# A change to a kernel

A Trainium2 kernel in raw Bass. Each change is traced through the code before it is run; then its result is given, and at the end why.

## The inputs

From the reference program:

~~~python
kernel_name = 'mk_seq_preln_d1_jaxref_r4_d938a2'
_drawn_inputs = setup_inputs
def setup_inputs(seed: int=0):
    np.random.seed(seed)
    _w = jnp.asarray
    def _L0_attn_setup():
        import jax, jax.numpy as jnp
        import numpy as np
        H = 1024
        D = H // 4
        key = jax.random.key(seed)
        k1, k2, k3, k4, k5 = jax.random.split(key, 5)
        x = jax.random.normal(k1, (4, 1024, H), dtype=jnp.float32)
        s_in = 1.0 / np.sqrt(H)
        Wqkv = jax.random.normal(k2, (H, 3 * D), dtype=jnp.float32) * s_in
        bqkv = jax.random.normal(k3, (3 * D,), dtype=jnp.float32) * 0.01
        Wo = jax.random.normal(k4, (D, H), dtype=jnp.float32) * (1.0 / np.sqrt(D))
        bo = jax.random.normal(k5, (H,), dtype=jnp.float32) * 0.01
        return {'x': x, 'Wqkv': Wqkv, 'bqkv': bqkv, 'Wo': Wo, 'bo': bo}
    _L0_attn_in = _L0_attn_setup()
    def _L0_ffn_setup():
        import jax, jax.numpy as jnp
        import numpy as np
        HID, INT, LAT, NE, K = (1024, 2048, 512, 8, 2)
        LN_EPS = 1e-05
        def _layernorm(x, gamma, beta):
            mu = jnp.mean(x, axis=-1, keepdims=True)
            var = jnp.var(x, axis=-1, keepdims=True)
            return (x - mu) * jax.lax.rsqrt(var + LN_EPS) * gamma + beta
        key = jax.random.key(seed)
        ks = jax.random.split(key, 8)
        s = lambda d: 1.0 / np.sqrt(d)
        return {'hidden_states': jax.random.normal(ks[0], (4, 512, HID), jnp.float32), 'gate_w': jax.random.normal(ks[1], (HID, NE), jnp.float32) * s(HID), 'up_w': jax.random.normal(ks[2], (HID, INT), jnp.float32) * s(HID), 'down_w': jax.random.normal(ks[3], (INT, HID), jnp.float32) * s(INT), 'fc1_w': jax.random.normal(ks[4], (HID, LAT), jnp.float32) * s(HID), 'fc2_w': jax.random.normal(ks[5], (LAT, HID), jnp.float32) * s(LAT), 'expert_w': jax.random.normal(ks[6], (LAT, LAT), jnp.float32), 'ln_gamma': jnp.ones((HID,), jnp.float32), 'ln_beta': jnp.zeros((HID,), jnp.float32)}
    _L0_ffn_in = _L0_ffn_setup()
    _d = {'L0_attn_x': _L0_attn_in['x'], 'L0_attn_Wqkv': _L0_attn_in['Wqkv'], 'L0_attn_bqkv': _L0_attn_in['bqkv'], 'L0_attn_Wo': _L0_attn_in['Wo'], 'L0_attn_bo': _L0_attn_in['bo'], 'L0_ffn_gate_w': _L0_ffn_in['gate_w'], 'L0_ffn_up_w': _L0_ffn_in['up_w'], 'L0_ffn_down_w': _L0_ffn_in['down_w'], 'L0_ffn_fc1_w': _L0_ffn_in['fc1_w'], 'L0_ffn_fc2_w': _L0_ffn_in['fc2_w'], 'L0_ffn_expert_w': _L0_ffn_in['expert_w'], 'L0_ffn_ln_gamma': _L0_ffn_in['ln_gamma'], 'L0_ffn_ln_beta': _L0_ffn_in['ln_beta']}
    _x0 = _d['L0_attn_x']
    _d['L0_attn_x'] = jax.random.normal(jax.random.fold_in(jax.random.key(seed), 1), (2, 2048, 1024), dtype=_x0.dtype)
    del _x0
    return _d
def setup_inputs(seed=0):
    import zlib
    import numpy as np
    out = dict(_drawn_inputs(seed))
    spreads = {'L0_ffn_ln_gamma': (1.0, 0.2), 'L0_ffn_ln_beta': (0.0, 0.1)}
    factors = {'L0_attn_bqkv': 4.043, 'L0_attn_bo': 5.323}
    for name, (base, spread) in spreads.items():
        noise = np.random.default_rng([zlib.crc32(name.encode()), seed]).standard_normal(out[name].shape)
        drawn = base * np.exp(spread * noise) if base else spread * noise
        out[name] = jnp.asarray(drawn.astype(out[name].dtype))
    for name, factor in factors.items():
        out[name] = (out[name] * factor).astype(out[name].dtype)
    return out
~~~

## The kernel

This version passes the check below. Parts that the changes do not touch are left out, as marked.

~~~python
from contextlib import ExitStack
import concourse.bass as bass
from concourse import mybir
ALU = mybir.AluOpType
ACT = mybir.ActivationFunctionType
AX = mybir.AxisListType
F32 = mybir.dt.float32
F32R = mybir.dt.float32r
I32 = mybir.dt.int32
H = 1024
S = 2048
NB = 2
# ... lines 13 to 20 left out
class Line:
    def __init__(self, count):
        self.count, self.items, self.seen = count, [], {}
    def wait(self, *marks):
        for m in marks:
            if m is not None and self.seen.get(id(m[0]), 0) < m[1]:
                self.seen[id(m[0])] = m[1]
                self.items.append((None, m[0].sem, m[1]))
    def do(self, fn, *args, **kw):
        self.items.append((fn, args, kw, None, 0))
    def sig(self, fn, *args, **kw):
        self.count.n += 1
        self.items.append((fn, args, kw, self.count.sem, 1))
        return self.count, self.count.n
    def dma(self, fn, count, out, in_):
        count.n += 16
        self.items.append((fn, (out, in_), {}, count.sem, 16))
        return count, count.n
    def emit(self, eng):
        for it in self.items:
            if it[0] is None:
                eng.wait_ge(it[1], it[2])
# ... lines 43 to 46 left out
class Later:
    def __init__(self):
        self.gens = []
    def add(self, gen):
        self.gens.append(gen)
    def tick(self, n=1):
        while n and self.gens:
            n -= 1
            try:
                next(self.gens[0])
            except StopIteration:
                self.gens.pop(0)
                n += 1
    def drain(self):
        while self.gens:
            self.tick()
def layer(nc, x, wqkv, bqkv, wo, bo, gate, upw, fc1, down, expt, fc2, gamma, beta, ident_c, quad_c,
          x1d, x2d, qd, kd, vd, e2d, out):
    ctx = ExitStack()
    with ctx:
        def count(name):
            return Count(ctx.enter_context(nc.semaphore(name)))
        used = []
        def sb(name, shape, kb, dt=F32):
            used.append(name)
            return nc.alloc_sbuf_tensor_at(name, shape, dt, offset=BASE + int(kb * KB))
        pe, act, dve, pool = (Line(count(n)) for n in ("c_pe", "c_act", "c_dve", "c_pool"))
        sp = Line(None)
        V, A, G, E, D = nc.vector, nc.scalar, nc.gpsimd, nc.tensor, nc.sync.dma_start
        ps = ctx.enter_context(nc.psum_tensor("ps", [128, 8, 512], F32))
        ident = sb("ident", [128, 128], 216)
        quad = sb("quad", [128, 128], 216.5)
        bvb = sb("bvb", [128, 2, 128], 217)
# ... lines 80 to 96 left out
        rst2 = sb("rst2", [128, 8], 220.3125)
        tmp2 = sb("tmp2", [128, 8], 220.34375)
        nm2 = sb("nm2", [128, 8], 220.75)
# ... lines 100 to 108 left out
        kT = [sb("kh", [128, 4, 2, 512], 0, F32R), sb("kl", [128, 4, 2, 512], 16, F32R)]
        vv = [sb("vh", [128, 2, 16, 128], 32, F32R), sb("vl", [128, 2, 16, 128], 48, F32R)]
# ... lines 111 to 115 left out
        wh = sb("wh", [128, 8, 768], 64, F32R)
        wl = sb("wl", [128, 8, 768], 88, F32R)
        xh = sb("xh", [128, 8, 512], 112, F32R)
        xl = sb("xl", [128, 8, 512], 144, F32R)
# ... lines 120 to 126 stand in the diff
        qs = [sb("q0", [128, 2, 2, 256], 136, F32R), sb("q1", [128, 2, 2, 256], 140, F32R)]
        woh = sb("woh", [128, 2, 1024], 144, F32R)
# ... lines 129 to 147 stand in the diff
        bet = sb("bet", [128, 1024], 160)
        latT = [[sb(f"lat{k}{p}", [128, 512], 144 + 4 * k + 2 * p, F32R) for p in range(2)] for k in range(4)]
        oa = sb("oa", [128, 4, 512], 164)
        xr = [sb(f"xr{i}", [128, 1024], kb) for i, kb in enumerate((172, 176, 184, 188))]
# ... lines 152 to 155 left out
        of = out.rearrange("b s h -> (b s) h")
# ... lines 157 to 163 left out
        c_vsp = count("d_vsp")
        c_q = [count("d_q0"), count("d_q1")]
        c_kl = [count(f"d_kl{i}") for i in range(4)]
        c_vl = [count("d_vl0"), count("d_vl1")]
# ... lines 168 to 175 stand in the diff
        c_out = [count(f"d_out{i}") for i in range(4)]
        def mm3(o, ah, al, bh, bl, first, last, fin=False):
            pe.do(E.matmul, o, ah, bh, start=first, stop=False)
            pe.do(E.matmul, o, ah, bl, start=False, stop=False)
            if fin:
                return pe.sig(E.matmul, o, al, bh, start=False, stop=last)
            pe.do(E.matmul, o, al, bh, start=False, stop=last)
        def split(hi, lo, src, ready, low=None):
            act.wait(*ready)
            m = act.sig(A.copy, hi, src)
            line, eng = low or (dve, V)
            line.wait(m)
            return line.sig(eng.tensor_tensor, lo, src, hi.bitcast(F32), ALU.subtract)
# ... lines 189 to 206 left out
        later = Later()
        m_xi = [None, None]
        m_xi_free = [None, None]
        def load_xi(slot, src, *ready, g0=0, g1=16, done=None):
            sp.wait(m_xi_free[slot], *ready)
# ... lines 212 to 214 left out
        st_free = [None] * 5
        st_n = [0]
        def stage_load(stages, src, *ready, cols=1024):
            s = st_n[0] % len(stages)
            st_n[0] += 1
            sp.wait(st_free[s], *ready)
# ... lines 221 to 225 left out
        def load_f2(k, low, lo=0, hi=1024):
# ... lines 227 to 231 left out
        m_pe_slab = {}
# ... lines 233 to 244 left out
        def combine1a(m):
            pe.wait(m, m_cst, m_bank.get(6))
            return pe.sig(E.matmul, ps[:, 6, 0:32], quad[:, :], mv1[:, :, :].rearrange("p a b -> p (a b)"),
                          start=True, stop=True)
        def diff1(c, m):
            dve.wait(m)
            pv = ps[:, 6, 0:32].rearrange("p (a b) -> p a b", b=2)
            dve.wait(m_norm.get(c - 1))
# ... lines 253 to 261 left out
        m_comb = []
        def rstd1(m, m2, done):
# ... lines 264 to 266 left out
            yield from rsqrt(var1[:, :], rst1[:, :], tmp1[:, :], m, done)
        def norm1(c, g0, g1, ready):
            pool.wait(ready)
            for g in range(g0, g1):
# ... lines 271 to 277 stand in the diff
            if j == 7:
                m_xi_free[slot] = m
            return m
        def slab(n, j, hi, lo, m_turn, hold, low):
            m_xt_free[n] = split(hi[:, j, :], lo[:, j, :], XT[n][:, :], [m_turn, hold], low)
            return m_xt_free[n]
# ... lines 284 to 286 left out
        def slab1(c, j):
            low = (pool, G) if c or j else (dve, V)
            m_slab[c, j] = slab(j % 4, j, xh, xl, m_turn[c, j], m_pe_slab.get((c - 1, j)), low)
        m_bank = {}
# ... lines 291 to 306 left out
        def e2_evac(lt):
            for hh in range(2):
                bank = e2_bank[lt, hh]
                act.wait(m_e2end[lt, hh])
                m_bank[bank] = act.sig(A.copy, e2s[lt][:, 512 * hh:512 * hh + 512], ps[:, bank, :])
        def e2_store(lt):
            act.wait(m_bank[e2_bank[lt, 0]], m_bank[e2_bank[lt, 1]])
# ... lines 314 to 316 left out
        on_dve, on_pool = (dve, V), (pool, G)
# ... lines 318 to 337 left out
        m_cst = sp.dma(D, c_cst, bias[:, :], bqkv)
# ... lines 339 to 349 left out
        def load_w(part, half, low):
# ... lines 351 to 356 left out
            def rest():
                line, eng = low
                line.wait(ma)
# ... lines 360 to 364 left out
        done = []
# ... lines 366 to 369 left out
        pe.wait(m_comb[0])
# ... lines 371 to 375 left out
        for g in range(16):
            xg = XI[0][:, g, :]
            line, eng = on_pool if g in (1, 3, 5, 7, 9, 11, 13) else on_dve
            line.wait(done[0])
# ... lines 380 to 389 left out
        m_vfree = [None, None]
# ... lines 391 to 415 left out
        def qload(C, *ready):
            qc = 8 * order[C // 8] + C % 8
            sp.wait(m_qdone[qc], *ready)
            m_q[C] = sp.dma(D, c_q[C % 2], qs[C % 2][:, :, :, :].rearrange("p l d c -> p (l d c)").bitcast(F32),
                            qd[qc].rearrange("p l d c -> p (l d c)"))
        order = [1, 0]
        m_kt = {}
        m_vt = [None, None]
# ... lines 424 to 433 stand in the diff
        m_rinv = {}
        m_x1st, m_x2st = {}, {}
        m_x2w = {}
        m_pvend = {}
        m_wodone = {}
        def tok(g):
            return 2048 * order[g // 16] + 128 * (g % 16)
        def xload(C):
            for i in range(2):
                g = 2 * C + i
                sp.wait(m_stt.get(g - 2))
# ... lines 445 to 468 stand in the diff
            dve.sig(V.tensor_scalar, nm2[:, 0:2], mv2[:, :, 0], -1.0, None, ALU.mult)
            yield
            m = dve.sig(V.tensor_scalar, var2[:, 0:2], mv2[:, :, 1], EPS, None, ALU.add)
            yield
            done = []
# ... lines 474 to 484 stand in the diff
            C, i = divmod(g, 2)
            if kb == 0:
                pe.wait(m_q[C])
            pe.wait(m_kt[kb], m_sfree.get((g - 1, kb)))
            q, cols = qs[C % 2], slice(128 * i, 128 * i + 128)
            for d in range(2):
                m = mm3(ps[:, kb, :], q[:, 0, d, cols], q[:, 1, d, cols], kT[0][:, kb, d, :], kT[1][:, kb, d, :],
                        d == 0, d == 1, fin=d == 1)
            m_s[g, kb] = m
            dve.wait(m, m_nm.get(g - 1))
            m_mx[kb] = dve.sig(V.reduce_max, mx[:, kb:kb + 1], ps[:, kb, :], AX.X)
            later.tick()
# ... lines 497 to 524 stand in the diff
                                                    accum_out=rs[:, kb:kb + 1])
        def sums(g):
            dve.wait(m_exp[g])
            m_rsr[g] = dve.sig(V.reduce_sum, rs[:, 4:5], rs[:, 0:4], AX.X)
            dve.wait(m_rsr[g], m_stt.get(g - 8))
            m_rinv[g] = dve.sig(V.reciprocal, rinv[:, g % 8:g % 8 + 1], rs[:, 4:5])
# ... lines 531 to 602 stand in the diff
            later.tick()
            dve.wait(mf)
            m_st2[i] = dve.sig(V.bn_stats, st2[:, i, hh, :], x1t[i][:, cols])
            return mf
        r1 = {c: [] for c in range(9)}
        for c in range(8):
            b, kb = divmod(c, 4)
            prep = prep1(c + 1) if c + 1 < 8 else iter([None] * 8)
            m_ct = [None] * 4
            for j in range(8):
                pe.wait(m_slab[c, j])
                for ct in range(4):
                    if j == 0:
                        pe.wait(m_qkfree[ct], m_bank.get(ct))
                    cols = slice(256 + 128 * ct, 384 + 128 * ct)
# ... lines 618 to 635 left out
                    m_e2_out = m_e2s[3]
                if c == 0 and j in (3, 4):
                    load_w(0, j - 3, on_pool)()
                if c == 7 and j == 0:
# ... lines 640 to 645 stand in the diff
                next(prep)
# ... lines 647 to 655 stand in the diff
                    hi, lo = kT[0][:, kb, d, :], kT[1][:, kb, d, :]
                    src, tgt = ps[:, ct, :], bias[:, ct:ct + 1]
                    act.wait(m_ksp.get(c - 4))
                    if c == 0:
                        act.wait(m_e2_out)
                else:
                    hi = qst[:, :, 0, d, :]
                    lo = qst[:, :, 1, d, :]
                    src, tgt = ps[:, ct, :].rearrange("p (c t) -> p c t", c=2), bias[:, ct:ct + 1]
                    act.wait(m_qsp)
                act.wait(m_ct[ct])
                ma = act.sig(A.activation, hi, src, ACT.Identity, bias=tgt, scale=1.0)
                dve.wait(ma)
# ... lines 669 to 679 left out
            for t in range(4):
                bank = 4 + t % 2
                pe.wait(m_vfree[t % 2], m_bank[bank])
# ... lines 683 to 695 left out
                pv = ps[:, bank, 0:256].rearrange("p (d c) -> p d c", d=2)
                act.wait(m, m_vsp.get(c - 4))
                if c == 0:
                    act.wait(m_e2_out)
# ... lines 700 to 712 stand in the diff
                    m_vsp[c] = sp.dma(D, c_vsp, vd[p].rearrange("d p k c -> p d k c")[:, :, 4 * kb:4 * kb + 4, :],
                                      vv[p][:, :, 4 * kb:4 * kb + 4, :].bitcast(F32))
        NBK = 8
        PER = 40
        def rows(n):
# ... lines 718 to 721 left out
        m_x2 = {}
        m_fc1_end = {}
        m_lgd = {}
        m_logit = {}
# ... lines 726 to 738 stand in the diff
            for e in range(lo, hi):
                g, x = divmod(e, 8)
                dve.wait(m_junk[e % 2])
                m_logit[n] = m_junk[e % 2] = dve.sig(
# ... lines 743 to 776 left out
                return down[p, k]
            return e2d[p, k - 8].rearrange("p a b -> p (a b)")
        def fetch(K):
            if K < NBK * PER:
# ... lines 781 to 798 stand in the diff
                                            low)
        m_hfree = [None] * 16
        m_h = {}
        m_lat = {}
        m_rl = [None, None]
# ... lines 804 to 808 left out
        def tail(n, base):
# ... lines 810 to 818 left out
            m_nm = dve.sig(V.tensor_scalar, nm3[:, 0:4], mv3[:, :, 0], -1.0, None, ALU.mult)
            m3 = dve.sig(V.tensor_scalar, var3[:, 0:4], mv3[:, :, 1], EPS, None, ALU.add)
            done = []
# ... lines 822 to 824 left out
            for t0 in (0, 2):
                ms = {}
                for hh in range(2):
                    cols = slice(512 * hh, 512 * hh + 512)
                    for t in (t0, t0 + 1):
                        dve.wait(done[0], m_gb, ms.get(t))
# ... lines 831 to 843 left out
        def last_tail(n, base, ts):
# ... lines 845 to 859 left out
            for hh in range(2):
                z, src, cols = half(t1, hh)
                act.wait(m_nm, m_first_down)
                ma = act.sig(A.activation, z, src, ACT.Identity, bias=nm3[:, t1:t1 + 1], scale=1.0)
                pool.wait(ma, m_gb)
                mz[t1, hh] = pool.sig(G.tensor_tensor, z, z, gam[:, cols], ALU.mult)
            done = []
            for i, _ in enumerate(rsqrt(var3[:, two], rst3[:, two], tmp3[:, two], m3, done)):
                if i in (2, 6):
                    hh = i // 6
                    z, src, cols = half(t0, hh)
# ... lines 871 to 873 left out
            for t, hh in ((t0, 0), (t0, 1), (t1, 0), (t1, 1)):
                z, _, cols = half(t, hh)
                if (t, hh) == (t0, 1):
                    act.wait(mz[t, hh], done[0])
                    ma = act.sig(A.activation, z, z, ACT.Copy, scale=rst3[:, t:t + 1])
                    pool.wait(ma, m_xbt[n, t])
                    m = pool.sig(G.tensor_tensor, xr[t][:, cols], z, xr[t][:, cols], ALU.add)
                else:
                    dve.wait(mz[t, hh], done[0], m_xbt[n, t])
# ... lines 883 to 886 left out
        def start_gate():
            sp.wait(m_pvend[14, 1])
            for i in range(4):
                m = sp.dma(D, c_gate, gateb[32 * i:32 * i + 32, :, :],
# ... lines 891 to 978 stand in the diff
            p, kk = divmod(K % PER - 20, 10)
            wv = [w[:, :].rearrange("p (a c) -> p a c", a=2) for w in ring[K % 3]]
            ends = {}
            for a in range(2):
                src = hT[2 * kk + a] if kk < 8 else latT[2 * (kk - 8) + a]
                for t in ts:
                    pe.wait(m_h[n, 2 * kk + a])
                    if kk == 0 and a == 0:
                        pe.wait(m_upfree[t] if p == 0 else m_hifree[t])
                    ends[t] = mm3(ps[:, 4 * p + t, :], src[0][:, 128 * t:128 * t + 128],
                                  src[1][:, 128 * t:128 * t + 128], wv[0][:, a, :], wv[1][:, a, :],
# ... lines 990 to 996 stand in the diff
                K = PER * n + k
                pe.wait(rdy[K])
                wh_, wl_ = ring[K % 3]
                if k < 20:
                    bank = k % 4 if k < 16 else 4 + k - 16
                    if k < 16:
                        pe.wait(m_upfree[bank])
                    else:
                        pe.wait(m_hifree[bank - 4])
                    wv = [w[:, :].rearrange("p (j c) -> p j c", j=8) for w in (wh_, wl_)]
                    for j in range(8):
                        pe.wait(m_x2[n, j])
                        m = mm3(ps[:, bank, :], wv[0][:, j, :], wv[1][:, j, :], x2h[:, j, :], x2l[:, j, :],
                                j == 0, j == 7, fin=j == 7)
                    fre[K] = m
                    src = ps[:, bank, :]
                    if k == 19:
# ... lines 1014 to 1020 stand in the diff
                        fetch(K + 6)
                        dve.wait(ma)
                        md = dve.sig(V.tensor_tensor, r[:, :], r[:, :], r[:, :], ALU.mult)
                        dst = hT[k]
                        hold = m_hfree[k]
                    else:
                        dve.wait(m, m_sbc[n], m_rl[k % 2])
# ... lines 1028 to 1032 left out
                        hold = m_end[n - 1, 1][3] if n else None
                    act.wait(md, hold)
                    ma = act.sig(A.copy, dst[0][:, :], r[:, :])
                    dve.wait(ma)
                    m_rl[k % 2] = m_h[n, k] = dve.sig(V.tensor_tensor, dst[1][:, :], r[:, :], dst[0][:, :].bitcast(F32),
                                                      ALU.subtract)
                else:
                    p, kk = divmod(k - 20, 10)
                    if n == NBK - 1 and k >= 37:
                        if k == 37:
                            for ts in ((0, 1), (2, 3)):
                                for i in range(3):
                                    pe.wait(rdy[K + i])
# ... lines 1046 to 1060 left out
                    if p == 0 and kk == 9:
                        for t in range(4):
                            act.wait(ends[t], m_oa.get(n - 1))
                            ma = act.sig(A.copy, oa[:, t, :], ps[:, t, :])
                            m_upfree[t] = ma
                            dve.wait(ma)
# ... lines 1067 to 1074 left out
                if k == (15 if n == 0 else 8):
                    later.drain()
# ... lines 1077 to 1079 left out
                if k == 15:
                    later.drain()
                if k == 20 and n + 1 < NBK:
                    load_x2(n + 1)
                if k in (21, 24, 27, 30):
                    t = (k - 21) // 3
                    sp.wait(m_out.get((n - 1, t)))
                    if n == 0:
                        sp.wait(*m_x1st.values(), *m_x2st.values())
# ... lines 1089 to 1117 left out
def kernel(**inputs):
# ... lines 1119 to 1147 left out
    for name, a in lay.items():
        a = _np.ascontiguousarray(a)
        arrays[f"in_{name}_dram"] = a
        args.append(nc.dram_tensor(f"in_{name}_dram", a.shape, _mybir.dt.from_np(a.dtype), kind="ExternalInput").ap())
    f32 = _mybir.dt.float32
    for name, shape in (("x1d", (4096, 1024)), ("x2d", (4096, 1024)), ("qd", (16, 128, 2, 2, 256)),
                        ("kd", (2, 4, 128, 1024)), ("vd", (2, 2, 128, 16, 128)), ("e2d", (2, 2, 128, 2, 512))):
        args.append(nc.dram_tensor(name, shape, f32, kind="Internal").ap())
    args.append(nc.dram_tensor("out_0_dram", v["L0_attn_x"].shape, f32, kind="ExternalOutput").ap())
# ... lines 1157 to 1159 left out
~~~

## The check

Each version is built for the chip and then run in the instruction-level simulator with its race detector on. The run must end, and the outputs must be finite and agree with the reference within bounds. A version can fail by a data race, a semaphore race, a deadlock, NaN or inf, wrong values, a read of memory that it has not written, or a refusal by the build. The simulator fills memory that was never written with NaN and refuses most reads of bytes that still belong to an earlier tile.

## Change 1, to the kernel above

~~~diff
--- before.py
+++ after.py
@@ -120,7 +120,7 @@
         qst = sb("qst", [128, 2, 2, 2, 256], 160, F32R)
         XI = [sb("xi0", [128, 16, 256], 192), sb("xi1", [128, 16, 256], 172)]
         XT = [sb("xt0", [128, 512], 208), sb("xt1", [128, 512], 210), sb("xt2", [128, 512], 168),
-              sb("xt3", [128, 512], 170), sb("xt4", [128, 512], 212), sb("xt5", [128, 512], 214)]
+              sb("xt3", [128, 512], 170)] + [sb(f"xt{4 + i}", [128, 512], 180 + 2 * i) for i in range(4)]
         stageA = [sb(f"sta{i}", [128, 1024], kb) for i, kb in enumerate((128, 132, 212, 136, 140))]
         pt = [[sb(f"pt{b}{p}", [128, 16, 256], 64 + 32 * b + 16 * p, F32R) for p in range(2)] for b in range(2)]
         prob = sb("prob", [128, 2048], 128)
@@ -129,19 +129,25 @@
         wol = sb("wol", [128, 2, 1024], 152, F32R)
         aT = [sb("ath", [128, 2, 256], 160, F32R), sb("atl", [128, 2, 256], 162, F32R)]
         xt = [sb("x0", [128, 1024], 164), sb("x1", [128, 1024], 168)]
-        x1s = [[sb("x10", [128, 1024], 172), sb("x11", [128, 1024], 176)],
-               [sb("x12", [128, 1024], 192), sb("x13", [128, 1024], 196)]]
-        x2s = [[sb("x20", [128, 1024], 180), sb("x21", [128, 1024], 184)],
-               [sb("x22", [128, 1024], 200), sb("x23", [128, 1024], 204)]]
+        x1t = [sb("x10", [128, 1024], 172), sb("x11", [128, 1024], 176)]
+        pturn = sb("pturn", [128, 2048], 180)
+        pland = [sb("pland0", [128, 2048], 208), sb("pland1", [128, 2048], 200), sb("pland2", [128, 2048], 136)]
+        x2t = [sb("x20", [128, 1024], 192), sb("x21", [128, 1024], 196)]
+        x2c = sb("x2c", [128, 16, 256], 96)
+        x2e = [sb("x2e0", [128, 1024], 80), sb("x2e1", [128, 1024], 92)]
+        x2n = {13: [x2c[:, 0:8, 128:256], x2c[:, 8:16, 128:256]]}
+        for C in range(16):
+            if C != 13:
+                x2n[C] = [t[:, :] for t in (x2t if C < 13 else x2e if C == 14 else xt)]
         bob = sb("bob", [128, 1024], 188)
-        wos = sb("wos", [128, 2, 1024], 208)
+        wos = sb("wos", [128, 2, 1024], 192)
         x2h = sb("x2h", [128, 8, 512], 0, F32R)
         x2l = sb("x2l", [128, 8, 512], 16, F32R)
         hT = [[sb(f"h{k}{p}", [128, 512], (32 if k < 8 else 64) + 4 * k + 2 * p, F32R) for p in range(2)]
               for k in range(16)]
         ring = [[sb(f"w{i}{p}", [128, 1024], kb + 4 * p, F32R) for p in range(2)]
                 for i, kb in enumerate((128, 64, 72))]
-        stageF = [sb("stf0", [128, 1024], 136), sb("stf1", [128, 1024], 140), sb("stf2", [128, 1024], 212)]
+        stageF = [sb("stf0", [128, 1024], 212), sb("stf1", [128, 1024], 136), sb("stf2", [128, 1024], 140)]
         relu = [sb("relu0", [128, 512], 80), sb("relu1", [128, 512], 82)]
         gateb = sb("gateb", [128, 8, 256], 84)
         gam = sb("gam", [128, 1024], 92)
@@ -168,8 +174,9 @@
         c_wo = count("d_wo")
         c_bo = count("d_bo")
         c_x = [count("d_x0"), count("d_x1")]
-        c_x1 = [[count(f"d_x1{k}{i}") for i in range(2)] for k in range(2)]
-        c_x2 = [[count(f"d_x2{k}{i}") for i in range(2)] for k in range(2)]
+        c_x1 = [count("d_x10"), count("d_x11")]
+        c_x2 = [count("d_x20"), count("d_x21")]
+        c_sh = count("d_sh")
         c_gate = count("d_gate")
         c_gb = count("d_gb")
         c_xr = [count(f"d_xr{i}") for i in range(4)]
@@ -271,7 +278,7 @@
                 xg = XI[c % 2][:, g, :]
                 m_norm[c] = pool.sig(G.tensor_scalar, xg, xg, nmean1[:, g:g + 1], rst1[:, g:g + 1],
                                      ALU.add, ALU.mult)
-        m_xt_free = [None] * 6
+        m_xt_free = [None] * 8
         def turn(slot, j, n, *ready):
             dve.wait(*ready, m_xt_free[n])
             m = dve.sig(V.transpose, XT[n][:, :].rearrange("p (g b) -> p g b", b=32), XI[slot][:, :, 32 * j:32 * j + 32])
@@ -424,10 +431,8 @@
         m_s = {}
         m_sfree = {}
         m_exp = {}
-        m_tr = {}
         m_pt = {}
-        m_tfree = [None, None]
-        m_pvfree = m_wfree = m_bob = None
+        m_pvfree = m_bob = None
         m_at = None
         m_xb, m_xload = {}, {}
         m_stt = {}
@@ -445,24 +450,27 @@
                 if C == 0:
                     sp.wait(m_qsp, m_xi_free[1], m_xt_free[2], m_xt_free[3])
                 m_xload[g] = sp.dma(D, c_x[i], xt[i][:, :], xf[tok(g):tok(g) + 128, :])
-        def xadd(C, line=pool, eng=G):
+        def xadd(C):
             for i in range(2):
                 g = 2 * C + i
-                line.wait(m_xload[g], m_bob)
-                m_xb[g] = line.sig(eng.tensor_tensor, xt[i][:, :], xt[i][:, :], bob[:, :], ALU.add)
-        def x1x2(C):
-            k = C % 2 if C < 11 else 0
-            return x1s[k], x2s[k], k
-        def last_x1x2(C, marks, i):
-            c = [c for c in range(C) if x1x2(c)[2] == x1x2(C)[2]]
-            return marks[2 * c[-1] + i] if c else None
-        def ln2(C):
-            x1t, x2t, k = x1x2(C)
-            dve.wait(m_st2[1], m_st2[0])
+                dve.wait(m_xload[g], m_bob)
+                m_xb[g] = dve.sig(V.tensor_tensor, xt[i][:, :], xt[i][:, :], bob[:, :], ALU.add)
+        def cut(C, a):
+            return a.rearrange("p (k c) -> p k c", c=128) if C == 13 else a
+        def store1(C):
             for i in range(2):
                 g = 2 * C + i
                 sp.wait(m_stt[g])
-                m_x1st[g] = sp.dma(D, c_x1[k][i], x1d[tok(g):tok(g) + 128, :], x1t[i][:, :])
+                m_x1st[g] = sp.dma(D, c_x1[i], x1d[tok(g):tok(g) + 128, :], x1t[i][:, :])
+        def store2(C, i):
+            g = 2 * C + i
+            sp.wait(m_x2w[g])
+            m_x2st[g] = sp.dma(D, c_x2[i], cut(C, x2d[tok(g):tok(g) + 128, :]), x2n[C][i])
+        def ln2(C):
+            dve.wait(m_st2[1], m_st2[0])
+            if C != 6:
+                store1(C)
+            for i in range(2):
                 m = dve.sig(V.bn_aggr, mv2[:, i, :], st2[:, i, :, :].rearrange("p a b -> p (a b)"))
                 yield
             dve.wait(m, m_x2w.get(2 * C - 1))
@@ -474,11 +482,13 @@
             yield from rsqrt(var2[:, 0:2], rst2[:, 0:2], tmp2[:, 0:2], m, done)
             for i in range(2):
                 g = 2 * C + i
-                pool.wait(done[0], m_stt[g], last_x1x2(C, m_x2st, i))
-                m_x2w[g] = pool.sig(G.tensor_scalar, x2t[i][:, :], x1t[i][:, :], nm2[:, i:i + 1], rst2[:, i:i + 1],
+                pool.wait(done[0], m_stt[g], m_x2st.get(g - 2))
+                if C == 14:
+                    pool.wait(m_pvend[14, 1])
+                m_x2w[g] = pool.sig(G.tensor_scalar, x2n[C][i], cut(C, x1t[i][:, :]), nm2[:, i:i + 1], rst2[:, i:i + 1],
                                     ALU.add, ALU.mult)
-                sp.wait(m_x2w[g])
-                m_x2st[g] = sp.dma(D, c_x2[k][i], x2d[tok(g):tok(g) + 128, :], x2t[i][:, :])
+                if C not in (5, 6):
+                    store2(C, i)
                 yield
         m_st2 = [None, None]
         def s_unit(g, kb):
@@ -497,28 +507,34 @@
         m_mx = [None] * 4
         m_nm = {}
         m_rsr = {}
-        def t_unit(g, u):
+        m_turnp, m_shuf = {}, {}
+        def land(g):
+            return g % 2 if g < 31 else 2
+        def turn_p(g, kb):
+            dve.wait(m_sfree[g, kb], m_shuf.get(g - 1))
+            m_turnp[g] = dve.sig(V.transpose,
+                                 pturn[:, :].rearrange("p (k s b) -> p s k b", k=4, b=32)[:, 4 * kb:4 * kb + 4],
+                                 prob[:, 512 * kb:512 * kb + 512].rearrange("q (s a k) -> q s k a", k=4, a=32))
+        def shuffle(g):
+            sp.wait(m_turnp[g], *[m_pt[h, u] for h in (g - 1, g - 2) if h >= 0 and land(h) == land(g) for u in range(4)])
+            if g == 0:
+                sp.wait(m_xt_free[0], m_xt_free[1], st_free[2])
+            for i in range(4):
+                m_shuf[g] = sp.dma(D, c_sh, pland[land(g)][:, 512 * i:512 * i + 512], pturn[32 * i:32 * i + 32, :])
+        def pt_unit(g, u, low=None):
             C, i = divmod(g, 2)
-            bank = 4 + u % 2
-            pe.wait(m_exp[g], m_tfree[u % 2], m_cst)
-            for r in range(4):
-                k = 4 * u + r
-                op = pe.sig if r == 3 else pe.do
-                m = op(E.transpose, ps[:, bank, 128 * r:128 * r + 128], prob[:, 128 * k:128 * k + 128], ident[:, :])
-            m_tr[g] = m
-            src = ps[:, bank, :].rearrange("p (k c) -> p k c", k=4)
-            hi, lo = (pt[C % 2][p][:, 4 * u:4 * u + 4, 128 * i:128 * i + 128] for p in range(2))
-            act.wait(m, m_pvend.get((C - 2, 1)))
-            ma = act.sig(A.copy, hi, src)
-            dve.wait(ma)
-            m_tfree[u % 2] = m_pt[g, u] = dve.sig(V.tensor_tensor, lo, src, hi.bitcast(F32), ALU.subtract)
-            later.tick()
+            src = pland[land(g)][:, :].rearrange("p (i s b) -> p s i b", i=4, b=32)[:, 4 * u:4 * u + 4]
+            hi, lo = (pt[C % 2][p][:, 4 * u:4 * u + 4, 128 * i:128 * i + 128].rearrange("p s (i b) -> p s i b", b=32)
+                      for p in range(2))
+            m_pt[g, u] = split(hi, lo, src, [m_shuf[g], m_pvend.get((C - 2, 1)), m_pe_slab[7, 7]] +
+                                             ([m_x2st[26], m_x2st[27]] if g == 31 else []),
+                                             low or on_pool)
         def softmax(g):
             dve.wait(*m_mx, m_exp.get(g - 1))
             m = dve.sig(V.reduce_max, nm[:, 4:5], mx[:, 0:4], AX.X)
             dve.wait(m)
             m_nm[g] = dve.sig(V.tensor_scalar, nm[:, 0:1], nm[:, 4:5], -1.0 / 16, None, ALU.mult)
-            act.wait(m_nm[g], m_tr.get(g - 1), m_rsr.get(g - 1))
+            act.wait(m_nm[g], m_turnp.get(g - 1), m_rsr.get(g - 1))
             for kb in range(4):
                 m_exp[g] = m_sfree[g, kb] = act.sig(A.activation, prob[:, 512 * kb:512 * kb + 512], ps[:, kb, :],
                                                     ACT.Exp, bias=nm[:, 0:1], scale=1.0 / 16,
@@ -531,72 +547,90 @@
         def pv_part(C, d, u):
             src = pt[C % 2]
             if u == 0:
-                pe.wait(m_wfree if d else m_pvfree, m_vt[d])
+                pe.wait(m_wofree[2] if d else m_pvfree, m_vt[d])
             pe.wait(m_pt[2 * C, u], m_pt[2 * C + 1, u])
             for k in range(4 * u, 4 * u + 4):
                 m = mm3(ps[:, 6 + d, 0:256], vv[0][:, d, k, :], vv[1][:, d, k, :], src[0][:, k, :],
                         src[1][:, k, :], k == 0, k == 15, fin=k == 15)
             if u == 3:
                 m_pvend[C, d] = m
+        def load_k(kb):
+            sp.wait(m_s[15, kb])
+            for p in range(2):
+                m_kt[kb] = sp.dma(D, c_kl[kb], kT[p][:, kb, :, :].rearrange("p d c -> p (d c)").bitcast(F32), kd[p, kb])
+        def load_v(d):
+            sp.wait(m_pvend[7, d])
+            for p in range(2):
+                m_vt[d] = sp.dma(D, c_vl[d], vv[p][:, d, :, :].rearrange("p k c -> p (k c)").bitcast(F32),
+                                 vd[p, d].rearrange("p k c -> p (k c)"))
         def pv_evac(C, d):
             src = ps[:, 6 + d, 0:256]
             act.wait(m_pvend[C, d], m_wodone.get(C - 1), m_qsp)
             ma = act.sig(A.copy, aT[0][:, d, :], src)
-            if C == 7:
-                for p in range(2):
-                    sp.wait(m_pvend[C, d])
-                    m_vt[d] = sp.dma(D, c_vl[d], vv[p][:, d, :, :].rearrange("p k c -> p (k c)").bitcast(F32),
-                                      vd[p, d].rearrange("p k c -> p (k c)"))
+            if C == 7 and d == 0:
+                load_v(d)
             dve.wait(ma)
             return dve.sig(V.tensor_tensor, aT[1][:, d, :], src, aT[0][:, d, :].bitcast(F32), ALU.subtract)
-        def wo_units(C):
-            nonlocal m_wfree
-            for u in range(4):
-                wo_next(C, u)
+        m_wofree = [None] * 3
         def wo_next(C, u):
-            nonlocal m_wfree
-            if u % 2 == 0:
-                m_wfree = wo_unit(C, u, 7, m_wfree)
+            nonlocal m_pvfree
+            banks = [(4, m_wofree[0]), (5, m_wofree[1]), (7, m_wofree[2]), (4, None)]
+            if C in (6, 14):
+                banks[3] = (3, m_sfree[2 * C + 3, 3])
+            if C == 7:
+                banks = [(6, m_pvfree)] + banks[:3]
+            elif u == 3 and C not in (6, 14):
+                banks[3] = (4, m_wofree[0])
+            m = wo_unit(C, u, banks)
+            bank = banks[u][0]
+            if bank == 6:
+                m_pvfree = m
+            elif bank == 3:
+                m_sfree[2 * C + 3, 3] = m
             else:
-                m_tfree[u // 2] = wo_unit(C, u, 4 + u // 2, m_tfree[u // 2])
+                m_wofree[(4, 5, 7).index(bank)] = m
         def pv_first(C):
             nonlocal m_pvfree
-            if C in (7, 15):
-                later.add(ln2(C - 1))
             for u in range(4):
-                if C >= 1 and C not in (7, 8, 15):
-                    wo_next(C - 1, u)
                 pv_part(C, 0, u)
-                if C in (7, 15):
-                    later.tick(3)
+                later.tick(3)
                 if C == 15:
-                    ffn_start[4 + u]()
-            if C >= 1 and C not in (7, 8, 15):
-                later.add(ln2(C - 1))
+                    ffn_start[u]()
             m_pvfree = pv_evac(C, 0)
         def pv_second(C):
             for u in range(4):
                 pv_part(C, 1, u)
-                later.tick(2)
-                if C == 14:
-                    ffn_start[8 + u]()
-            return pv_evac(C, 1)
+                later.tick(3)
+                if C == 15:
+                    ffn_start[4 + u]()
+            m_wofree[2] = pv_evac(C, 1)
+            return m_wofree[2]
         m_wl = []
-        def wo_unit(C, u, bank, free):
+        m_womm = {}
+        def wo_half(C, u, d, bank, free):
             i, hh = divmod(u, 2)
-            g = 2 * C + i
-            pe.wait(m_at, free, m_wo)
-            for d in range(2):
-                rows = slice(128 * i, 128 * i + 128)
-                cols = slice(512 * hh, 512 * hh + 512)
-                m = mm3(ps[:, bank, :], aT[0][:, d, rows], aT[1][:, d, rows], woh[:, d, cols], wol[:, d, cols],
-                        d == 0, d == 1, fin=d == 1)
+            pe.wait(free, m_wo)
+            if u < 2:
+                pe.wait(m_at if d else m_pvfree)
+            rows = slice(128 * i, 128 * i + 128)
+            cols = slice(512 * hh, 512 * hh + 512)
+            m = mm3(ps[:, bank, :], aT[0][:, d, rows], aT[1][:, d, rows], woh[:, d, cols], wol[:, d, cols],
+                    d == 0, d == 1, fin=d == 1)
+            m_womm[C, u] = m
             if u == 3:
                 m_wodone[C] = m
-            x1t = x1x2(C)[0]
-            dve.wait(m, m_xb[g], m_rinv[g], last_x1x2(C, m_x1st, i), last_x1x2(C, m_x2w, i))
-            if C < 2:
-                dve.wait(m_xi_free[0])
+        def wo_unit(C, u, banks):
+            if u == 0:
+                for d in range(2):
+                    for v in range(2):
+                        wo_half(C, v, d, *banks[v])
+            if u >= 2:
+                for d in range(2):
+                    wo_half(C, u, d, *banks[u])
+            i, hh = divmod(u, 2)
+            g, bank, m = 2 * C + i, banks[u][0], m_womm[C, u]
+            cols = slice(512 * hh, 512 * hh + 512)
+            dve.wait(m, m_xb[g], m_rinv[g], m_x1st.get(g - 2), m_x2w.get(g - 2))
             mf = dve.sig(V.scalar_tensor_tensor, x1t[i][:, cols], ps[:, bank, :], rinv[:, g % 8:g % 8 + 1],
                          xt[i][:, cols], ALU.mult, ALU.add)
             m_stt[g] = mf
@@ -640,6 +674,8 @@
                     qload(0, st_free[3], m_xt_free[0])
                     qload(1, st_free[4])
                     m_bo = sp.dma(D, c_bo, bob[:, :], bo.partition_broadcast(128))
+                    sp.wait(m_xi_free[0])
+                    m_wos = sp.dma(D, c_wo, wos[:, :, :], wo)
                 if c or j >= 1:
                     next(prep)
             if c == 0:
@@ -647,9 +683,6 @@
                 dve.wait(m_cst)
                 for d in range(2):
                     m_bvb = dve.sig(V.tensor_copy, bvb[:, d, :], bias[:, 4 + d:5 + d].to_broadcast([128, 128]))
-            if c == 7:
-                sp.wait(m_xt_free[0], m_xt_free[1], st_free[2])
-                m_wos = sp.dma(D, c_wo, wos[:, :, :], wo)
             for ct in (2, 3, 0, 1):
                 d = ct % 2
                 if ct >= 2:
@@ -700,13 +733,27 @@
                 vhi, vlo = vv[0][:, :, 4 * kb + t, :], vv[1][:, :, 4 * kb + t, :]
                 ma = act.sig(A.copy, vhi, pv)
                 dve.wait(ma)
-                m_vfree[t % 2] = m_tfree[t % 2] = m_v = dve.sig(V.tensor_tensor, vlo, pv, vhi.bitcast(F32), ALU.subtract)
+                m_vfree[t % 2] = m_wofree[t % 2] = m_v = dve.sig(V.tensor_tensor, vlo, pv, vhi.bitcast(F32), ALU.subtract)
                 m_vt = [m_v, m_v]
                 if c == 7 and t == 1:
+                    pe.wait(m_wos, m_bvb, m_bank[7], m_comb[-1])
+                    for hh in range(2):
+                        for d in range(2):
+                            op = pe.sig if d else pe.do
+                            m = op(E.matmul, ps[:, 6 + hh, :], bvb[:, d, :], wos[:, d, 512 * hh:512 * hh + 512],
+                                   start=d == 0, stop=d == 1)
+                    dve.wait(m, m_bo)
+                    m_bob = m_wofree[2] = m_pvfree = dve.sig(
+                        V.tensor_tensor, bob[:, :], ps[:, 6:8, :].rearrange("p a b -> p (a b)"), bob[:, :], ALU.add)
+                if c == 7 and t <= 1:
                     for u in range(4):
                         pe.wait(m_qkfree[u])
-                        s_unit(0, u)
-                    softmax(0)
+                        s_unit(t, u)
+                    softmax(t)
+                    for u in range(4):
+                        turn_p(t, u)
+                    shuffle(t)
+                    sums(t)
             if b == 0:
                 sp.wait(m_v)
                 for p in range(2):
@@ -726,13 +773,13 @@
         m_xi2 = {}
         def load_x2(n):
             load_xi(0, x2d[rows(n):rows(n) + 512, :], *[m_x2st[g] for g in tiles(n)], m_logit.get(n - 1),
-                    *[m[g] for m in (m_x1st, m_x2st) for g in (18, 19)])
+                    *[m_x2st[g] for g in (24, 25)], m_pt[29, 3])
             m_xi2[n] = m_xi[0]
         m_turn2 = {}
         def turn2(n, j):
-            m_turn2[n, j] = turn(0, j, j % 2 if n else (0, 1, 4, 5)[j % 4], m_xi2[n])
+            m_turn2[n, j] = turn(0, j, j % 2 if n else 4 + j % 4, m_xi2[n], m_pt[31, 3] if n else m_shuf[31])
         def slab2(n, j):
-            m_x2[n, j] = slab(j % 2 if n else (0, 1, 4, 5)[j % 4], j, x2h, x2l, m_turn2[n, j],
+            m_x2[n, j] = slab(j % 2 if n else 4 + j % 4, j, x2h, x2l, m_turn2[n, j],
                               m_fc1_end[n - 1] if n else m_s[31, j // 2], on_dve if n else on_pool)
         def logits(n, lo, hi):
             dve.wait(m_xi2[n], m_gate[0], m_lgd.get(n - 1))
@@ -781,18 +828,16 @@
                 k = K % PER
                 hold = [m_e2_out] if K < PER and k >= 28 else []
                 if K == 0:
-                    hold = [m_s[29, 3]]
-                if K == 1:
-                    hold = [m_s[31, 3]]
-                if K == 2:
-                    hold = [m_x2[0, 6], m_x2[0, 7]]
+                    hold = [m_pt[30, 3]]
+                if K in (1, 2):
+                    hold = [m_pt[31, 3]]
                 s, t, m = stage_load(stageF, src_of(K), *hold)
                 stg[K] = (s, t, m)
         def weights(K, low=(pool, G)):
             if K < NBK * PER:
                 s, t, m = stg.pop(K)
                 if K == 0:
-                    act.wait(m_tr[31])
+                    act.wait(m_turnp[31])
                 if K == 1:
                     act.wait(m_pvend[14, 1])
                 rdy[K] = st_free[s] = split(ring[K % 3][0][:, :], ring[K % 3][1][:, :], t[:, :], [m, fre.get(K - 3)],
@@ -891,88 +936,121 @@
                            gate[:, 256 * i:256 * i + 256].partition_broadcast(32))
             m_gate.append(m)
             fetch(1)
+            fetch(2)
         ffn_start = [
-            None, start_gate, lambda: slab2(0, 4), lambda: slab2(0, 5),
-            lambda: weights(0, on_dve), lambda: slab2(0, 6), lambda: slab2(0, 7), lambda: (fetch(2), fetch(3)),
-            lambda: (fetch(0), turn2(0, 4)), lambda: turn2(0, 5), lambda: turn2(0, 6), lambda: turn2(0, 7),
+            lambda: turn2(0, 0), lambda: (turn2(0, 1), slab2(0, 0)), lambda: (turn2(0, 2), slab2(0, 1)),
+            lambda: (turn2(0, 3), slab2(0, 2), slab2(0, 3)), lambda: (turn2(0, 4), slab2(0, 4)),
+            lambda: (turn2(0, 5), slab2(0, 5)), lambda: (turn2(0, 6), slab2(0, 6)), lambda: turn2(0, 7),
         ]
-        act.wait(m_wos, m_pe_slab[7, 7])
-        ma = act.sig(A.copy, woh[:, :, :], wos[:, :, :])
-        pool.wait(ma)
-        m_wo = pool.sig(G.tensor_tensor, wol[:, :, :], wos[:, :, :], woh[:, :, :].bitcast(F32), ALU.subtract)
-        m_pvfree = m_comb[-1]
-        for C in range(17):
-            for i in range(2):
-                g = 2 * C + i
-                pc = C - 1
-                if i == 1 and pc >= 0:
+        for u in range(4):
+            pt_unit(0, u, on_dve if u % 2 else on_pool)
+        qload(2, m_s[1, 3])
+        for g in range(2, 34):
+            i, pc = g % 2, g // 2 - 1
+            if i == 1 and g not in (17, 33):
+                xload(pc)
+            if g == 17:
+                m_at = pv_second(pc)
+                xadd(pc)
+            if g < 32 and g not in (16, 18):
+                for u in range(4):
+                    s_unit(g, u)
+                if g == 15:
+                    load_k(0)
+                if i == 1:
+                    softmax(g)
+                for u in range(4):
+                    if g in (15, 31):
+                        break
+                    pt_unit(g - 1, u, on_dve if g == 2 and u % 2 else on_pool)
+                if i == 0:
+                    softmax(g)
+            if g in (16, 32):
+                for u in range(4):
+                    pt_unit(g - 1, u)
+            if g == 2:
+                act.wait(m_wos, m_pe_slab[7, 7])
+                ma = act.sig(A.copy, woh[:, :, :], wos[:, :, :])
+                pool.wait(ma)
+                m_wo = pool.sig(G.tensor_tensor, wol[:, :, :], wos[:, :, :], woh[:, :, :].bitcast(F32), ALU.subtract)
+            if g == 18:
+                for u in range(4):
+                    turn_p(17, u)
+                shuffle(17)
+                sums(17)
+                for t in range(2):
+                    store2(6, t)
+                load_v(1)
+            if i == 0:
+                for u in range(4):
+                    if pc >= 1:
+                        wo_next(pc - 1, u)
+                    if g < 32 and g not in (16, 18):
+                        turn_p(g, u)
+                if g in (16, 32):
                     xload(pc)
-                    if pc < 15:
-                        xadd(pc)
-                if g == 17:
-                    m_at = pv_second(pc)
+                if g == 32:
+                    start_gate()
+                if pc >= 1:
+                    later.add(ln2(pc - 1))
+                    later.tick(2)
                 if g == 18:
-                    wo_units(pc - 1)
-                    sums(17)
-                    later.add(ln2(7))
-                if 0 < g < 32 and g != 16:
                     for u in range(4):
                         s_unit(g, u)
-                        t_unit(g - 1, u)
-                        if g == 31:
-                            slab2(0, u)
-                elif g in (16, 32):
                     for u in range(4):
-                        t_unit(g - 1, u)
-                        if u == 0:
-                            continue
-                        for w in (u - 1, u)[:1 + u // 3]:
-                            mf = wo_unit(pc - 1, w, w, m_sfree[g - 1, w])
-                            m_sfree[g - 1, w] = mf
-                        if g == 32:
-                            ffn_start[u]()
-                    if g == 16:
-                        pv_first(pc)
-                        for u in range(4):
-                            s_unit(g, u)
-                if 0 < g < 32:
+                        pt_unit(g - 1, u)
                     softmax(g)
+                    for u in range(4):
+                        turn_p(g, u)
+                if g < 32 and g != 16:
+                    shuffle(g)
+                pv_first(pc)
+                if g == 16:
+                    for u in range(4):
+                        s_unit(g, u)
+                    softmax(g)
+                    for u in range(4):
+                        turn_p(g, u)
+                    shuffle(g)
+                    qload(9, m_s[15, 3])
+                    store1(6)
+            else:
+                if g < 32 and g != 17:
+                    for u in range(4):
+                        turn_p(g, u)
+                    shuffle(g)
+                if g not in (15, 17, 31, 33):
+                    xadd(pc)
+                if g != 17:
+                    m_at = pv_second(pc)
+                if g == 33:
+                    slab2(0, 7)
+                    xadd(pc)
+                if g in (15, 31):
+                    for u in range(4):
+                        pt_unit(g - 1, u)
+                    xadd(pc)
+                later.drain()
                 if g == 15:
-                    for kb in range(4):
-                        for p in range(2):
-                            sp.wait(m_s[15, kb])
-                            m_kt[kb] = sp.dma(D, c_kl[kb],
-                                              kT[p][:, kb, :, :].rearrange("p d c -> p (d c)").bitcast(F32), kd[p, kb])
-                if g in (1, 2):
-                    cols = slice(512 * (g - 1), 512 * g)
-                    pe.wait(m_wos, m_bvb, m_bank[7], m_bob)
-                    for d in range(2):
-                        op = pe.sig if d else pe.do
-                        m = op(E.matmul, ps[:, 7, :], bvb[:, d, :], wos[:, d, cols], start=d == 0, stop=d == 1)
-                    dve.wait(m, m_bo)
-                    m_bob = m_wfree = dve.sig(V.tensor_tensor, bob[:, cols], ps[:, 7, :], bob[:, cols], ALU.add)
-                if i == 0 and pc >= 0 and g != 16:
-                    pv_first(pc)
-                if i == 1 and pc >= 0 and g != 17:
-                    m_at = pv_second(pc)
-                if g < 32 and g != 17:
-                    sums(g)
-                if g == 28:
-                    load_x2(0)
-                if g == 30:
-                    for j in range(4):
-                        turn2(0, j)
-                if i == 1 and C + 2 < 16:
-                    qload(C + 2, m_s[2 * C + 1, 3])
+                    for kb in range(1, 4):
+                        load_k(kb)
+                    for t in range(2):
+                        store2(5, t)
+                if g < 28 and g != 15:
+                    qload(g // 2 + 2, m_s[g, 3])
+            if g < 32 and g != 17:
+                sums(g)
+            if g == 31:
+                load_x2(0)
+                fetch(0)
         later.drain()
-        xadd(15, dve, V)
-        for K in (1, 2):
-            weights(K)
+        for K in range(3):
+            weights(K, on_pool if K else on_dve)
             fetch(K + 3)
-        for u, (bank, free) in enumerate(((7, m_at), (4, m_tfree[0]), (5, m_tfree[1]), (6, m_pvfree))):
-            m_wl.append(wo_unit(15, u, bank, free))
+        for u in range(4):
+            m_wl.append(wo_unit(15, u, ((4, m_wofree[0]), (5, m_wofree[1]), (7, m_at), (6, m_pvfree))))
         later.add(ln2(15))
-        sp.wait(*m_wl)
+        sp.wait(*m_wl, m_x2st[29])
         sp.dma(D, c_gb, gam[:, :], gamma.partition_broadcast(128))
         m_gb = sp.dma(D, c_gb, bet[:, :], beta.partition_broadcast(128))
         def down_units(n, K, ts):
@@ -990,7 +1068,7 @@
                                   kk == 0 and a == 0, kk == 9 and a == 1, fin=a == 1 and (kk == 9 or t == ts[-1]))
             return ends
         m_upfree = [m_sfree[31, i] for i in range(4)]
-        m_hifree = [m_wl[1], m_wl[2], m_wl[3], m_wl[0]]
+        m_hifree = [m_wl[0], m_wl[1], m_wl[3], m_wl[2]]
         for n in range(NBK):
             base = rows(n)
             for k in range(PER):
@@ -1014,7 +1092,7 @@
                         m_fc1_end[n] = m
                     r = relu[k % 2]
                     if k < 16:
-                        act.wait(m, m_rl[k % 2])
+                        act.wait(m, m_rl[k % 2], m_x2st[28])
                         ma = act.sig(A.activation, r[:, :], src, ACT.Relu)
                         m_upfree[bank] = ma
                         weights(K + 3)
~~~

### Trace

**Step 1, inventory.**
- XT4–7 move to 180–188 KiB.
- x1 and x2 go from double sets to x1t (172–180) and x2t (192–200). C=13 uses x2c (96–112), C=14 uses x2e (80–84, 92–96), C=15 uses xt (164–172).
- New buffers: pturn 180–188, pland0 208–216, pland1 200–208, pland2 136–144. wos moves to 192, stageF to 212/136/140.
- Semaphores: c_x1 and c_x2 hold one per i, and c_sh is new.
- `t_unit` (PE transposes, banks 4/5) becomes `turn_p`, `shuffle` and `pt_unit`.
- wo units use banks 4, 5, 7, then 4, 3 or 6. The bob matmuls use banks 6 and 7 at c=7, t=1.
- K/V loads, stores, the main loop, `ffn_start`, fetch holds, `m_hifree`, and the relu and gam waits are rewritten.

**Step 2, the transpose arithmetic.** The input view is `"q (s a k) -> q s k a"` and the output view is `"p (k s b) -> p s k b"`. Block transposition gives pturn[32i+a, (k,s,b)] = prob[32i+b, 128s+4a+k]. The DMA sends rows of 2048 to rows of 512, so source row a, quarter k lands in partition 4a+k. Therefore pland[4a+k, 512i+32s+b] = prob[32i+b, 128s+4a+k], which is P transposed. `pt_unit` reads it as (s, i, b) and writes column 128i'+32i+b. The values are right. Each SBUF side steps partitions only in dim 0, at 32 against 128 partitions with 65,536 elements on both sides. The Trainium skill (DMA: Bandwidth & Descriptors) picks the engine count from a divisor of both slowest dims, so unequal dims are provided for. Whether the builder takes the two shapes is not printed. Every operand has at most three free dims, and GpSimd touches SBUF only.

**Step 3, can trace order deadlock?** Every wait names a mark returned by an instruction already queued, so the wait graph follows generation order. What remains is a missing key. `m_turnp[17]` and `m_rsr[17]` are made at g=18 before `softmax(18)`. `m_x2st[10]` and `[11]` are made at g=15 before ln2(6), which is added at g=16. `m_x2st[12]` comes at g=18 before ln2(7). `m_x1st[12]` comes at the end of g=16 before wo(7). ln2(13) enters at g=30 and drains at g=31, so `m_x2st[26]` exists for `pt_unit(31)`. No cycle and no missing key is visible.

**Step 4, pturn, pland and c_sh.** `turn_p(g)` waits `m_shuf.get(g - 1)`. `shuffle(g)` waits `m_turnp[g]`, so the next four DMAs on c_sh start only after the former 64 increments have arrived. No count can be met by later ones. pland0 at g=2 waits all `m_pt[0, u]`. g=17 waits `m_pt[15, u]`. g=31 uses slot 2 over qs, whose S matmuls precede exp(31) and turn_p(31). First uses: pland0 waits xt_free[0], [1] and st_free[2]. pland1 and wos sit in XI[0], and `sp.wait(m_xi_free[0])` at c=7, j=0 covers c=6, the last slot-0 chunk. pturn lies over XI[1], last read by DVE turns, and DVE writes it.

**Step 5, prob.** Exp(g) overwrites prob after `m_turnp.get(g - 1)`, the fourth DVE turn. `turn_p(0)` and `sums(0)` sit at c=7, t=0, before softmax(1) at t=1. Ordered.

**Step 6, bob and banks 6/7.** Those matmuls wait `m_wos, m_bvb, m_bank[7], m_comb[-1]`. The DVE add then sets m_bob, m_wofree[2] and m_pvfree, so pv(0) in both banks follows it.

**Step 7, wo banks.** C=0: u0 in 4, u1 in 5, u2 in 7, u3 in 4 with `m_wofree[0]` just renewed by u0's stt. C=6: u3 in bank 3 behind `m_sfree[15,3]`, which is replaced by the stt that `s_unit(16,3)` waits. C=7: bank 6 first, behind evac(7,0), and pv(8,0) then waits its stt. C=15: 4, 5, 7, 6, matched by `m_hifree = [wl0, wl1, wl3, wl2]`. Could d=0 read an unready aT? `m_pvfree` is evac(C,0) when wo(C) starts, because pv_first(C+1) comes later, and d=1 waits m_at. Interleaved halves of u0 and u1 are in different banks, so neither start flag clears the other's bits (PSUM page of the Trainium skill).

**Step 8, x1t and x2t reuse.** stt waits `m_x1st.get(g - 2)` and `m_x2w.get(g - 2)`. The pool write waits `m_x2st.get(g - 2)`. Each semaphore therefore has one store in flight. wos at 192 is read by the bob matmuls, the ACT copy and a GpSimd subtract. x2w[0] waits `m_stt[0]`, whose stt follows wo matmuls that waited `m_wo`, the mark of that subtract, and the bob matmuls reach it through m_bob, m_xb and stt.

**Step 9, x2 in pt space.** x2c for C=13 takes columns 128:256 of pt[1][0], last filled by g=27. pv(13) ends before stt(26), which ln2(13) waits. `pt_unit(30)` writes columns 0:128, disjoint. `pt_unit(31)` waits x2st[26] and [27] on ACT. x2e waits `m_pvend[14, 1]`. relu at 80 waits `m_x2st[28]`, and gam at 92 waits `m_x2st[29]`. gateb at 84–92 lies between them.

**Step 10, x2 of C=15 in xt, under oa.** Oa is written at n=0, k=29 with only `ends[t], m_oa` printed. Is the store from xt finished by then? At n=0, k=21, SP waits all `m_x2st.values()`. Fetches queued after it feed `weights(28)`, whose ACT wait precedes the oa copy, if fetching in the partly hidden down branch keeps the K+6/K+3 rhythm. It follows for any fetch after k=21 consumed before k=29.

**Step 11, FFN staging.** Fetch order stays 0, 1, 2. K=0 at 212 holds `m_pt[30,3]`, last reader of pland0. K=1 and 2 at 136/140 hold `m_pt[31,3]`. Slot phase was zero for the old layout too, since old hold K=0 on `m_s[29,3]` fits 136. Ring 0 waits turnp[31]. Rings 1 and 2 wait pvend[14,1]. `fetch(3)` follows `weights(0)`, which renews its slot's st_free.

**Step 12, second-phase turns.** load_x2(0) waits x2st[24], [25] and `m_pt[29,3]`, clearing 192–208. XT4–7 wait `m_shuf[31]`. turn2(0,4) reuses XT4 after slab2(0,0), already queued. Later n uses XT0/1 behind `m_pt[31,3]`. Each x2h slab j waits `m_s[31, j//2]`, matching 4 KiB per kb.

**Step 13, loads.** qload: 2 after the c loop, 3–8 at g=3..13, 9 at g=16, 10–15 at g=17..27. Each waits the last S of its slot's former chunk. load_k is complete before s_unit(16). load_v(1) at g=18 precedes pv_second(8) and waits pvend[7,1]. xload(7) at g=16 and xload(15) at g=32 follow their stt marks.

**Step 14, weighing.** No fault was found. The riskiest new access is the SBUF-to-SBUF shuffle with unequal shapes. Its data ordering is closed by `dve.wait(m_sfree[g, kb], m_shuf.get(g - 1))` and the `m_pt` waits, while its acceptance by the build stays unseen. The oa reuse rests partly on omitted fetch lines. The forecast is a pass.

Verdict before the run: it passes the check (chance of passing: 80 in 100).

### Result

The version passed the check.

## Why change 1 passed

A near version failed with a data race:

~~~text
RaceCondition: Single-core race (core 0)
WRITE(pland0_129) without proper synchronization with prior op READ(pland0_129) which is Pool instruction #197, but this WRITE is only synchronized with Pool instructions through #196. The current op is SDMA packets on HWDGE queue of SP (qSPDynamicHW) engines 0,1,2,3,4,5,6,7,8,9,10,11,12,13,14,15 (#100 on engine 0).
Prior Instruction I-10427 :  PL TensorTensor wait:S[c_act]>=161 out=[dt.float32r@pt01_114_set:[[4096, 128], [256, 4], [1, 128]]] in=[dt.float32@pland0_129_set:[[2048, 128], [32, 4], [512, 4], [1, 32]], dt.float32@pt00_113_set:[[4096, 128], [256, 4], [1, 128]]] op=AluOpType.subtract  update:S[c_pool]++1
[cut]
~~~

From that version to this one (the hunks that bear on the fault; 4 others are left out):

~~~diff
--- before.py
+++ after.py
@@ -517,5 +517,5 @@
                                  prob[:, 512 * kb:512 * kb + 512].rearrange("q (s a k) -> q s k a", k=4, a=32))
         def shuffle(g):
-            sp.wait(m_turnp[g], *[m_plfree[h] for h in range(g) if land(h) == land(g)][-1:])
+            sp.wait(m_turnp[g], *[m_pt[h, u] for h in (g - 1, g - 2) if h >= 0 and land(h) == land(g) for u in range(4)])
             if g == 0:
                 sp.wait(m_xt_free[0], m_xt_free[1], st_free[2])
~~~

The easiest break is reuse of `pland0`. `pt_unit(0, u, on_dve if u % 2 else on_pool)` splits one tile's subtracts between two engines: u=0 and 2 on GpSimd, u=1 and 3 on VectorE. The passing `shuffle` waits `m_pt[h, u]` for all four u, so both engines' last reads precede the next DMA into the slot.

The near version's `shuffle` waited on one mark per tile, `m_plfree[h]`. The line that sets it is not printed; if each unit overwrote it, and the units were split as in the printed code, the surviving mark for tile 0 was u=3's, a VectorE count, which says nothing about GpSimd's u=0 and u=2. The message fits: the SP-queue DMA write to `pland0` was ordered with Pool only through #196, while Pool #197, a subtract reading `pland0` into `pt01`, was unordered. That is likely u=0 or u=2 of tile 0 against `shuffle(2)`; tile and unit are not printed. The rule, that the write must be ordered after every prior reader, comes from the message. The passing version's code supplies the split engines.

Tile 1 is split the same way through `on_dve if g == 2 and u % 2 else on_pool`. From tile 2 on all four units use GpSimd, so `m_pt[29, 3]`, `m_pt[30, 3]` and `m_pt[31, 3]` carry that engine's last count for their tiles, and one mark is enough there.

On a chip. No chip run of this version is shown, and a pass in the simulator leaves that open.

The trace in hindsight. The forecast was right. Step 4 decided it: "pland0 at g=2 waits all `m_pt[0, u]`", the wait the near version lacked. It did not say that units 0 and 2 run on GpSimd and 1 and 3 on VectorE, which is why u=3's mark alone is not enough. Recounts agree: 65,536 elements on each side of a shuffle DMA, 64 increments per shuffle, 4 KiB per kb. The result settles step 2's doubt that the build takes the unequal DMA shapes. It also shows that the checker found no race in step 10's reuse of `xt` by `oa`. That step rested on hidden fetch lines, and step 11's slot phase on an inference from the old hold.

To carry over. When a buffer's readers are split over two engines, neither of which has waited for the other, and a DMA then refills it, check that the refill waits on a mark from each engine; the last mark recorded covers only its own.
